# A change to a kernel

A Trainium2 kernel in raw Bass. Each change is traced through the code before it is run; then its result is given, and at the end why.

## The inputs

From the reference program:

~~~python
kernel_name = 'mk_conv_attn_hybrid_d2_conv_nchw512_r4_4478a4'
~~~

The reference program's inputs, by name, type and shape:

~~~text
x: float32 [2, 128, 16, 16]
L0_conv_log_A: float32 [16]
L0_conv_dt_w: float32 [16]
L0_conv_dt_b: float32 []
L0_conv_ln_w: float32 [16, 16]
L0_conv_ln_b: float32 [16, 16]
L1_attn_w_qkv: float32 [384, 128]
L1_attn_w_out: float32 [128, 128]
L1_attn_b_out: float32 [128]
~~~

## The kernel

This version passes the check below. Parts that the changes do not touch are left out, as marked.

~~~python
import math
from contextlib import ExitStack
import concourse.bass as bass
from concourse import mybir
F32 = mybir.dt.float32
F16 = mybir.dt.float16
BF16 = mybir.dt.bfloat16
U32 = mybir.dt.uint32
I32 = mybir.dt.int32
ALU = mybir.AluOpType
ACT = mybir.ActivationFunctionType
AX_X = mybir.AxisListType.X
P = 128
B, C, HW = 2, 128, 256
D = 16
HALVES = HW // P
NT = B * HALVES
ROWS = P // D
GROUP = C // 32
HEADS, HD = 8, 16
HG = 4
NG = B * HEADS // HG
VW = 32
EPS = 1e-5
DECAY = -math.log(0.9)
LO, OUT_LO, SHL, SHR = 16, 32, 39, 40
WIN = 4
LN_EXP_SET = 6
WARM_Z, WARM_SCAN, WARM_MAX, WARM_PV, WARM_OUT = 1, 5, 2, 8, 7
SHIFT_UNIT = 256.0
def conv_attn_ffn(nc, x, log_A, dt_w, dt_b, ln_w, ln_b, w_qkv, w_out, b_out, out):
    with ExitStack() as ctx:
        def sb(name, shape, dt=F32):
            return ctx.enter_context(nc.sbuf_tensor(name, shape, dt))
        def sem(name):
            return ctx.enter_context(nc.semaphore(name))
        x_sb = sb("x_sb", [P, B, HW])
        wqkv_sb = sb("wqkv_sb", [P, 3, P])
        wout_sb = sb("wout_sb", [P, P])
        wout_pad = sb("wout_pad", [P, 2, HG, VW])
        params = sb("params", [5, P])
        loga_bc = sb("loga_bc", [P, D])
        dtb_bc = sb("dtb_bc", [P, 1])
        bout_bc = sb("bout_bc", [P, P])
        wT = sb("wT", [P, 3, P])
        woutT = sb("woutT", [P, 2, P])
        pcol = sb("pcol", [P, 5])
        dtw_blocks = sb("dtw_blocks", [P, ROWS])
        exp_loga = sb("exp_loga", [P, D])
        ident = sb("ident", [P, P])
        ident16 = sb("ident16", [P, P], F16)
        group_avg = sb("group_avg", [P, P])
        row_mask = sb("row_mask", [P, ROWS])
        qmk = sb("qmk", [P, HW], F16)
        index_less_16 = sb("index_less_16", [P, D])
        iota_i = sb("iota_i", [P, D])
        cst = sb("cst", [P, B, 6])
        cmv = sb("cmv", [P, B, 3])
        gmv = sb("gmv", [P, B, 3])
        negvar = sb("negvar", [P, B])
        rs_in = sb("rs_in", [P, 2, B])
        rs_ln = sb("rs_ln", [P, 2, B])
        rs = sb("rs", [P, 2, B])
        one_s = sb("one_s", [P, B])
        neg_ms = sb("neg_ms", [P, B])
        xh = sb("xh", [P, B, HW])
        y0 = sb("y0", [P, B, HW])
        xn = sb("xn", [P, NT, C])
        sp_abs = sb("sp_abs", [P, B, D])
        sp_exp = sb("sp_exp", [P, B, D])
        sp_ln = sb("sp_ln", [P, B, D])
        sp_relu = sb("sp_relu", [P, B, D])
        sp_sum = sb("sp_sum", [P, B, D])
        sp_a = sb("sp_a", [P, B, D])
        decay = sb("decay", [P, B, D, D])
        hs = sb("hs", [P, NT, C])
        t1 = sb("t1", [P, NT, C])
        t1b = sb("t1b", [P, NT, C])
# ... lines 79 to 88 left out
        v_aug = sb("v_aug", [P, NT, HEADS, VW])
# ... lines 90 to 94 left out
        on = sb("on", [P, NG, HW // VW, VW])
# ... lines 96 to 117 left out
        y_sb = sb("y_sb", [P, B, HW])
        ps = ctx.enter_context(nc.psum_tensor("ps", [P, 8, 512], F32))
        xhT_ps, aT_ps, y0T_ps = ps[:, 0:2, 0:HW], ps[:, 2:6:2, 0:HW], ps[:, 3:6:2, 0:HW]
        w_ps = ps[:, 6, :]
        g_ps = ps[:, 7, 0:6].rearrange("p (b k) -> p b k", k=3)
        pcol_ps = ps[:, 5, 0:5]
        z_ps = [ps[:, 7, HW:HW + D], ps[:, 1, HW:HW + D]]
        xtT_ps = ps[:, 0:2, 0:HW]
        qkv_ps = ps[:, 2:6, :]
        stacks_ps = [ps[:, bank, :].bitcast(F16).rearrange("p (o a t) -> p o a t", o=2, a=2) for bank in (6, 7, 6, 6)]
        s1_ps = [ps[:, 0, :], ps[:, 1, :]]
        s2_ps = [ps[:, 2:4, :], ps[:, 4:6, :]]
        woutT_ps = ps[:, 7, 0:2 * P]
        mT_ps = ps[:, 7, 0:HW // 2].bitcast(F16)
        pv_ps = [ps[:, bank, 0:HW] for bank in (6, 6, 6, 7)]
        proj_ps = [ps[:, 0, 0:HW].rearrange("p (t c) -> p t c", c=C), ps[:, 0:2, HW:HW + C]]
        y_ps = [ps[:, 4, 0:HW].rearrange("p (t c) -> p t c", c=C), ps[:, 4:6, HW:HW + C]]
        s_x = sem("x_in")
        s_wqkv, s_wout, s_params, s_bc = sem("wqkv_in"), sem("wout_in"), sem("params_in"), sem("bc_in")
        s_ident, s_gavg, s_consts, s_pad = sem("ident"), sem("gavg"), sem("consts"), sem("pads")
        s_pool = sem("pool_step")
        s_dve = sem("dve_step")
        s_act = sem("act_step")
        s_gst, s_gps, s_rsin, s_rs = sem("gstats"), sem("gavg_done"), sem("rs_in"), sem("rs_ready")
        s_y0c, s_xh, s_y0 = sem("y0_coefs"), sem("xh_ready"), sem("y0_ready")
        s_xhT, s_y0T, s_pcolT, s_wTp = sem("xhT_done"), sem("y0T_done"), sem("pcolT_done"), sem("wT_done")
        s_pcol, s_dtw, s_wT, s_ela = sem("pcol_ready"), sem("dtw_ready"), sem("wT_ready"), sem("expA_ready")
        s_xnv, s_xna, s_z = sem("xn_dve"), sem("xn_act"), sem("z_done")
        s_warm = sem("warm_ready")
        s_scan, s_tst = sem("scan_done"), sem("tstats_ready")
        s_abs = sem("abs_ready")
        s_spl, s_spa, s_dec, s_aT = sem("softplus_ln"), sem("softplus_a"), sem("decay_ready"), sem("aT_done")
        s_t1, s_tmv, s_trs, s_xt = sem("t1_ready"), sem("tvar_ready"), sem("trs_ready"), sem("xt_ready")
        s_xtTp, s_xtT, s_qkv = sem("xtT_done"), sem("xtT_ready"), sem("qkv_done")
        s_hi, s_v, s_lo = sem("hi_ready"), sem("v_ready"), sem("lo_ready")
        s_stacks, s_even, s_odd = sem("stacks_done"), sem("even_stacks"), sem("odd_stacks")
        s_s1, s_max, s_mp, s_mT = sem("s1_done"), sem("max_ready"), sem("mparts_ready"), sem("mT_done")
        s_mre, s_mro = sem("even_shifts"), sem("odd_shifts")
        s_s2, s_exp, s_pv, s_oT = sem("s2_done"), sem("exp_done"), sem("pv_done"), sem("oT_ready")
# ... lines 157 to 164 left out
        def twice(v):
            return v.rearrange("p (h d) -> p h d", d=HD).unsqueeze(2).broadcast_to([P, HEADS, 2, HD])
        def tiles(b):
            return range(HALVES * b, HALVES * (b + 1))
        def group_stacks(g, e):
            b, pair = g // 2, 2 * (g % 2)
            return stacks[:].rearrange("p o (a e) t -> p o a e t", e=2)[:, :, pair:pair + 2, e, HW * b:HW * (b + 1)]
        @block.sync
        def _(sp):
            xv = x.rearrange("b c h w -> c b (h w)")
            sp.dma_start(x_sb[:], xv).then_inc(s_x, 16)
            sp.dma_start(wqkv_sb[:], w_qkv.rearrange("(k p) h -> p k h", p=P)).then_inc(s_wqkv, 16)
            sp.dma_start(wout_sb[:], w_out).then_inc(s_wout, 16)
            yv = out.rearrange("b c h w -> c b (h w)")
            for b in range(B):
                sp.wait_ge(s_y[b], (1, HALVES)[b])
                sp.dma_start(yv[:, b, :], y_sb[:, b, :]).then_inc(s_out, 16)
            sp.wait_ge(s_out, 16 * B)
        @block.gpsimd
        def _(pool):
            given = {}
            def link(*many, s=s_pool):
                for ins in many:
                    given[s] = given.get(s, 0) + 1
                    ins.then_inc(s, 1)
                pool.wait_ge(s, given[s])
            link(pool.memset(ident[:], 0.0))
            link(pool.memset(group_avg[:], 1.0 / GROUP))
# ... lines 193 to 198 left out
            link(pool.affine_select(out=gv, in_=gv, compare_op=ALU.is_ge, fill=0.0, base=GROUP - 1,
                               pattern=[[GROUP, P // GROUP], [0, GROUP]], channel_multiplier=-1), s=s_gavg)
            link(pool.affine_select(out=row_mask[:], in_=row_mask[:], compare_op=ALU.is_ge, fill=0.0, base=0,
                                    pattern=[[-D, ROWS]], channel_multiplier=1))
            link(pool.affine_select(out=row_mask[:], in_=row_mask[:], compare_op=ALU.is_ge, fill=0.0, base=D - 1,
                               pattern=[[D, ROWS]], channel_multiplier=-1), s=s_gavg)
            pool.wait_ge(s_ident, 1)
            link(pool.tensor_copy(ident16[:], ident[:]), s=s_consts)
            qv, kv = (m.rearrange("p (g a e) t -> p g a e t", a=2, e=2) for m in (qT, kT))
            for e in range(2):
                free = slice(P // 2 * (1 - e), P // 2 * (2 - e))
                link(pool.memset(kT.rearrange("p (a e) t -> p a e t", e=2)[free, :, e, :], 0.0))
                if e == 0:
                    pool.wait_ge(s_xnv, HALVES)
                for a in range(2):
                    row = P // 2 * (1 - e) + VW * a
                    link(pool.memset(kv[row:row + 2, :, a, e, :], SHIFT_UNIT), s=s_pad)
                link(pool.memset(qT.rearrange("p (a e) t -> p a e t", e=2)[free, :, e, :], 0.0), s=s_pad)
            link(pool.memset(v_aug[:], 0.0))
            link(pool.memset(v_aug[:, :, :, HD:HD + 1], 1.0), s=s_pad)
            link(pool.memset(mparts[:], 0.0), s=s_pad)
            link(pool.iota(qmk[:], pattern=[[1, HW]], base=0, channel_multiplier=-1,
                           allow_small_or_imprecise_dtypes=True))
            link(pool.tensor_scalar(qmk[:], qmk[:], 0.0, 0.0, ALU.max, ALU.add), s=s_consts)
            link(pool.memset(wout_pad[:], 0.0))
            pool.wait_ge(s_wout, 16)
            pool.tensor_copy(wout_pad[:].rearrange("p g j w -> p (g j) w")[:, :, 0:HD],
                             wout_sb[:].rearrange("p (h d) -> p h d", d=HD)).then_inc(s_wpad, 1)
            link(pool.iota(iota_i[:], pattern=[[1, D]], base=0, channel_multiplier=0,
                      allow_small_or_imprecise_dtypes=True), s=s_consts)
            link(pool.iota(index_less_16[:], pattern=[[1, D]], base=-D, channel_multiplier=0,
                      allow_small_or_imprecise_dtypes=True), s=s_consts)
            pool.wait_ge(s_bc, 48)
            for b in range(B):
                pool.wait_ge(s_t1, b + 1)
                for t in tiles(b):
                    pool.tensor_tensor(t1b[:, t, :], t1[:, t, :], bout_bc[:], ALU.add).then_inc(s_t1b, 1)
            for g in range(NG - 1):
                pool.wait_ge(s_rsum, g + 1)
# ... lines 238 to 240 left out
            for t in range(NT):
                pool.wait_ge(s_xf, t + 1)
                pool.tensor_tensor(t3[:, t, :], t2[:, t, :], xf[:, t, :], ALU.add).then_inc(s_t2xf, 1)
        @block.scalar
        def _(act):
# ... lines 246 to 251 left out
            act.dma_start(params[4:5, :].rearrange("p (r d) -> p r d", d=D),
                          dt_w.rearrange("(a r d) -> a r d", a=1, r=1).broadcast_to([1, ROWS, D]))\
               .then_inc(s_params, 16)
            act.dma_start(loga_bc[:], log_A.rearrange("(a d) -> a d", a=1).broadcast_to([P, D])).then_inc(s_bc, 16)
            act.dma_start(dtb_bc[:], dt_b.broadcast_to([P, 1])).then_inc(s_bc, 16)
            act.dma_start(bout_bc[:], b_out.rearrange("(a d) -> a d", a=1).broadcast_to([P, P])).then_inc(s_bc, 16)
            steps = [0]
            def link(ins):
                steps[0] += 1
                ins.then_inc(s_act, 1)
                act.wait_ge(s_act, steps[0])
            act.wait_ge(s_rsin, 1)
            link(act.activation(rs_ln[:], rs_in[:], ACT.Ln))
            act.activation(rs[:], rs_ln[:], ACT.Exp, scale=-0.5).then_inc(s_rs, 1)
            act.wait_ge(s_y0c, 2)
            def y0_part(b):
                act.activation(y0[:, b, :], x_sb[:, b, :], ACT.Identity, bias=neg_ms[:, b:b + 1],
                               scale=one_s[:, b:b + 1]).then_inc(s_y0, 1)
            y0_part(0)
            act.wait_ge(s_pcol, 1)
            act.wait_ge(s_xhT, 2)
            for h in range(HALVES):
                act.activation(xn[:, HALVES + h, :], xhT_ps[:, 1, P * h:P * (h + 1)], ACT.Identity,
                               bias=pcol[:, 2 + h:3 + h], scale=pcol[:, h:h + 1]).then_inc(s_xna, 1)
            act.wait_ge(s_bc, 48)
            act.activation(exp_loga[:], loga_bc[:], ACT.Exp).then_inc(s_ela, 1)
            for b in range(B):
                act.wait_ge(s_z, b + 1)
                act.activation(sp_abs[:, b, :], z_ps[b], ACT.Abs, bias=dtb_bc[:]).then_inc(s_abs, 1)
                act.wait_ge(s_abs, b + 1)
                link(act.activation(sp_exp[:, b, :], sp_abs[:, b, :], ACT.Exp, scale=-1.0))
                act.activation(sp_ln[:, b, :], sp_exp[:, b, :], ACT.Ln, bias=1.0).then_inc(s_spl, 1)
                if b == 0:
                    y0_part(1)
                act.wait_ge(s_spa, b + 1)
                act.activation(decay[:, b, :, :], sp_a[:, b, :].unsqueeze(2).broadcast_to([P, D, D]),
                               ACT.Exp, scale=-1.0).then_inc(s_dec, 1)
            act.wait_ge(s_wTp, 1)
            act.mul(wT[:, 0, :], w_ps[:, 0:P], 1.0 / (math.sqrt(HD) * DECAY)).then_inc(s_wT, 1)
            act.copy(wT[:, 1:3, :], w_ps[:, P:3 * P].rearrange("p (k h) -> p k h", k=2)).then_inc(s_wT, 1)
            def by_channel(b):
                act.wait_ge(s_xtTp, b + 1)
                act.copy(xtT[:, HW * b:HW * (b + 1)], xtT_ps[:, b, :]).then_inc(s_xtT, 1)
            for b in range(B):
                act.wait_ge(s_tmv, 2 * b + 2)
# ... lines 297 to 301 left out
            def high_parts(t):
                act.wait_ge(s_qkv, t + 1)
                act.copy(q_parts[:, t, :, 0, :, :], twice(qkv_ps[:, t, 0:P])).then_inc(s_hi, 1)
                act.copy(k_parts[:, t, :, :, 0, :], twice(qkv_ps[:, t, P:2 * P])).then_inc(s_hi, 1)
            def v_part(t):
                act.wait_ge(s_lo, 2 * t + 2)
                if t == 0:
                    act.wait_ge(s_pad, 7)
                act.copy(v_aug[:, t, :, 0:HD],
                         qkv_ps[:, t, 2 * P:3 * P].rearrange("p (h d) -> p h d", d=HD)).then_inc(s_v, 1)
            def even_stacks(g):
                act.wait_ge(s_stacks, g + 1)
                act.copy(group_stacks(g, 0)[0:P // 2], stacks_ps[g][0:P // 2]).then_inc(s_even, 1)
            def even_shifts(g):
                act.wait_ge(s_mT, g + 1)
                act.copy(qT.rearrange("p (a e) t -> p a e t", e=2)[P // 2:P, 2 * (g % 2):2 * (g % 2) + 2, 0,
                                                                      HW * (g // 2):HW * (g // 2 + 1)],
                         mT_ps[P // 2:P, :].unsqueeze(1).broadcast_to([P // 2, 2, HW])).then_inc(s_mre, 1)
            def token_scale(b):
                act.wait_ge(s_fmv, 2 * b + 2)
                link(act.activation(fln[:, 2 * b:2 * b + 2], fmv[:, 2 * b:2 * b + 2, 1], ACT.Ln, bias=EPS))
                act.activation(frs[:, 2 * b:2 * b + 2], fln[:, 2 * b:2 * b + 2], ACT.Exp, scale=-0.5)\
                   .then_inc(s_frs, 1)
            def exponentials(c):
                act.wait_ge(s_s2, c + 1)
                act.activation(probs[:, 2 * c:2 * c + 2, :, :].rearrange("p h k q -> p (h k q)"),
                               s2_ps[c % 2].rearrange("p a n -> p (a n)"), ACT.Exp, scale=DECAY)\
                   .then_inc(s_exp, 1)
# ... lines 330 to 338 left out
            act.wait_ge(s_wo, 1)
            act.copy(woutT[:].rearrange("p g c -> p (g c)"), woutT_ps).then_inc(s_woT, 1)
            v_part(2)
            v_part(3)
# ... lines 343 to 354 left out
            act.wait_ge(s_yT, HALVES)
            act.copy(y_sb[:, 0, :].rearrange("p (t c) -> p t c", c=P), y_ps[0]).then_inc(s_y[0], 1)
            act.wait_ge(s_yT, HALVES + 1)
            act.copy(y_sb[:, 1, 0:P], y_ps[1][:, 0, :]).then_inc(s_y[1], 1)
        @block.vector
        def _(dve):
            steps = [0]
            def link(*many):
                for ins in many:
                    steps[0] += 1
                    ins.then_inc(s_dve, 1)
                dve.wait_ge(s_dve, steps[0])
            dve.memset(warm[:], 0.0).then_inc(s_warm, 1)
            dve.wait_ge(s_x, 16)
            link(*[dve.bn_stats(cst[:, b, :], x_sb[:, b, :]) for b in range(B)])
            link(*[dve.bn_aggr(cmv[:, b, 0:2], cst[:, b, :]) for b in range(B)])
            for b in range(B):
                dve.scalar_tensor_tensor(cmv[:, b, 2:3], cmv[:, b, 0:1], cmv[:, b, 0:1], cmv[:, b, 1:2],
                                         ALU.mult, ALU.add).then_inc(s_gst, 1)
            dve.wait_ge(s_gps, 1)
            link(dve.tensor_copy(gmv[:], g_ps))
            link(*[dve.scalar_tensor_tensor(negvar[:, b:b + 1], gmv[:, b, 0:1], gmv[:, b, 0:1], gmv[:, b, 2:3],
                                            ALU.mult, ALU.subtract) for b in range(B)])
            link(dve.tensor_scalar(rs_in[:, 0, :], negvar[:], -1.0, EPS, ALU.mult, ALU.add))
            dve.scalar_tensor_tensor(rs_in[:, 1, :], rs_in[:, 0, :], EPS, cmv[:, :, 1], ALU.mult, ALU.add)\
               .then_inc(s_rsin, 1)
            dve.wait_ge(s_pcolT, 1)
            dve.tensor_copy(pcol[:], pcol_ps).then_inc(s_pcol, 1)
            dve.wait_ge(s_pcol, 1)
            dve.wait_ge(s_gavg, 2)
            dve.tensor_scalar(dtw_blocks[:], row_mask[:], pcol[:, 4:5], None, ALU.mult).then_inc(s_dtw, 1)
            dve.wait_ge(s_rs, 1)
            for b in range(B):
                dve.tensor_scalar(xh[:, b, :], x_sb[:, b, :], cmv[:, b, 0:1], rs[:, 1, b:b + 1],
                                  ALU.subtract, ALU.mult).then_inc(s_xh, 1)
                if b == 0:
                    dve.tensor_scalar(one_s[:], rs[:, 0, :], 1.0, None, ALU.add).then_inc(s_y0c, 1)
                    dve.scalar_tensor_tensor(neg_ms[:], gmv[:, :, 0], -1.0, rs[:, 0, :], ALU.mult, ALU.mult)\
                       .then_inc(s_y0c, 1)
            dve.wait_ge(s_xhT, 1)
            for h in range(HALVES):
                dve.tensor_scalar(xn[:, h, :], xhT_ps[:, 0, P * h:P * (h + 1)], pcol[:, h:h + 1], pcol[:, 2 + h:3 + h],
                                  ALU.mult, ALU.add).then_inc(s_xnv, 1)
            dve.wait_ge(s_bc, 48)
            for b in range(B):
                dve.wait_ge(s_abs, b + 1)
                link(dve.tensor_scalar(sp_relu[:, b, :], z_ps[b], dtb_bc[:], 0.0, ALU.add, ALU.max))
                dve.wait_ge(s_spl, b + 1)
                link(dve.tensor_tensor(sp_sum[:, b, :], sp_relu[:, b, :], sp_ln[:, b, :], ALU.add))
                dve.wait_ge(s_ela, 1)
                dve.tensor_tensor(sp_a[:, b, :], sp_sum[:, b, :], exp_loga[:], ALU.mult).then_inc(s_spa, 1)
            def scan(b):
                dve.wait_ge(s_aT, b + 1)
                dve.wait_ge(s_xna if b else s_xnv, 2)
                for t in tiles(b):
                    dve.tensor_tensor_scan(hs[:, t, :], aT_ps[:, b, P * (t % 2):P * (t % 2 + 1)], xn[:, t, :], 0.0,
                                           ALU.mult, ALU.add).then_inc(s_scan, 1)
            def add_y0(b):
                dve.wait_ge(s_y0T, b + 1)
                dve.wait_ge(s_scan, 2 * b + 2)
                dve.tensor_tensor(t1[:, 2 * b:2 * b + 2, :], y0T_ps[:, b, :].rearrange("p (t c) -> p t c", c=C),
                                  hs[:, 2 * b:2 * b + 2, :], ALU.add).then_inc(s_t1, 1)
                dve.wait_ge(s_t1, b + 1)
                for t in tiles(b):
                    dve.bn_stats(tst[:, t, :], t1[:, t, :]).then_inc(s_tst, 1)
            def aggregate(b):
                for t in tiles(b):
                    dve.wait_ge(s_tst, t + 1)
                    dve.bn_aggr(tmv[:, t, :], tst[:, t, :]).then_inc(s_tmv, 1)
            def norm_tokens(b):
                dve.wait_ge(s_trs, b + 1)
                dve.wait_ge(s_tmv, 2 * b + 2)
                for t in tiles(b):
                    dve.tensor_scalar(xt[:, t, :], t1[:, t, :], tmv[:, t, 0:1], trs[:, t:t + 1],
                                      ALU.subtract, ALU.mult).then_inc(s_xt, 1)
            scan(0)
            add_y0(0)
# ... lines 432 to 437 left out
            def low_parts(t):
                dve.wait_ge(s_hi, 2 * t + 2)
                dve.tensor_tensor(q_parts[:, t, :, 1, :, :], twice(qkv_ps[:, t, 0:P]), q_parts[:, t, :, 0, :, :],
                                  ALU.subtract).then_inc(s_lo, 1)
                dve.tensor_tensor(k_parts[:, t, :, :, 1, :], twice(qkv_ps[:, t, P:2 * P]), k_parts[:, t, :, :, 0, :],
                                  ALU.subtract).then_inc(s_lo, 1)
            def odd_stacks(g):
                dve.wait_ge(s_stacks, g + 1)
                dve.tensor_copy(group_stacks(g, 1)[P // 2:P], stacks_ps[g][P // 2:P]).then_inc(s_odd, 1)
            def odd_shifts(g):
                dve.wait_ge(s_mT, g + 1)
                dve.tensor_copy(qT.rearrange("p (a e) t -> p a e t", e=2)[0:P // 2, 2 * (g % 2):2 * (g % 2) + 2, 1,
                                                                             HW * (g // 2):HW * (g // 2 + 1)],
                                mT_ps[0:P // 2, :].unsqueeze(1).broadcast_to([P // 2, 2, HW])).then_inc(s_mro, 1)
            def by_query(g):
                dve.wait_ge(s_pv, g + 1)
                dve.transpose(pvq[:, g, :, :].rearrange("p a w -> p (a w)"), pv_ps[g]).then_inc(s_pvq, 1)
            def invert(g):
                dve.wait_ge(s_pvq, g + 1)
                dve.reciprocal(rsum[:, g, :], pvq[:, g, :, HD]).then_inc(s_rsum, 1)
            def normalise(g):
                dve.wait_ge(s_rsum, g + 1)
                dve.tensor_tensor(on[:, g, :, :], pvq[:, g, :, :],
                                  rsum[:, g, :].unsqueeze(2).broadcast_to([P, HW // VW, VW]), ALU.mult)\
                   .then_inc(s_on, 1)
            def by_dim(g):
                dve.wait_ge(s_on, g + 1)
                dve.transpose(oT[:, g, :], on[:, g, :, :].rearrange("p a w -> p (a w)")).then_inc(s_oT, 1)
            def residual(b):
                dve.wait_ge(s_proj, b + 1)
                dve.wait_ge(s_t1b, 2 * b + 2)
                dve.tensor_tensor(t2[:, 2 * b:2 * b + 2, :], proj_ps[b],
                                  t1b[:, 2 * b:2 * b + 2, :], ALU.add).then_inc(s_t2, 1)
            def token_stats(b):
                dve.wait_ge(s_t2, b + 1)
                link(*[dve.bn_stats(fst[:, t, :], t2[:, t, :]) for t in tiles(b)])
                for t in tiles(b):
                    dve.bn_aggr(fmv[:, t, :], fst[:, t, :]).then_inc(s_fmv, 1)
            def token_norm(b):
                dve.wait_ge(s_frs, b + 1)
                dve.wait_ge(s_fmv, 2 * b + 2)
                for t in tiles(b):
                    dve.tensor_scalar(xf[:, t, :], t2[:, t, :], fmv[:, t, 0:1], frs[:, t:t + 1],
                                      ALU.subtract, ALU.mult).then_inc(s_xf, 1)
            def find_channels(b):
                ts = slice(HALVES * b, HALVES * (b + 1))
# ... lines 484 to 494 left out
            def look_up(b):
                ts = slice(HALVES * b, HALVES * (b + 1))
                link(*[dve.tensor_scalar(amt[:, t:t + 1], idx[:, t, 2:3], sgn[:, t:t + 1], 16.0, ALU.mult, ALU.add)
                       for t in tiles(b)],
                     dve.scalar_tensor_tensor(val[:, ts], idx[:, ts, 1], 16.0, idx[:, ts, 0], ALU.mult, ALU.add))
                link(dve.tensor_tensor(shifted[:, ts], val[:, ts], amt[:, ts], ALU.logical_shift_left))
                link(*[dve.tensor_scalar(nib[:, ts, k], shifted[:, ts], 16 + 4 * k, 15, ALU.logical_shift_right,
                                         ALU.bitwise_and) for k in range(2)])
                link(dve.tensor_tensor(eq[:, ts, :, :],
                                       iota_i[:].unsqueeze(1).unsqueeze(1).broadcast_to([P, HALVES, 2, D]),
                                       nib[:, ts, :].unsqueeze(3).broadcast_to([P, HALVES, 2, D]), ALU.is_equal))
            def add_outputs(b):
                dve.wait_ge(s_t2xf, HALVES * (b + 1))
                for k in range(2):
                    for t in tiles(b):
                        if k == 1:
                            dve.wait_ge(s_add, t + 1)
                        window = t3[:, t, OUT_LO + WIN * k:OUT_LO + WIN * k + D]
                        dve.scalar_tensor_tensor(window, eq[:, t, k, :], twos[:, t:t + 1], window, ALU.mult, ALU.add)\
                           .then_inc((s_add, s_t3[b])[k], 1)
            def largest(h):
# ... lines 516 to 518 left out
                dve.tensor_reduce(negmax[:, g, :, quadrant], s1_ps[h % 2].rearrange("p (q k) -> p q k", q=HALVES),
                                  AX_X, ALU.max, negate=True).then_inc(s_max, 1)
                if h % HG == HG - 1:
                    dve.wait_ge(s_max, h + 1)
                    if g == 0:
                        dve.wait_ge(s_pad, 8)
                    parts = [mparts[:, g, :, :, i] for i in range(2)]
                    link(dve.tensor_scalar(parts[0], negmax[:, g, :, :], 1 / SHIFT_UNIT, None, ALU.mult))
                    dve.scalar_tensor_tensor(parts[1], negmax[:, g, :, :], 1 / SHIFT_UNIT, parts[0],
                                             ALU.mult, ALU.subtract).then_inc(s_mp, 1)
            low_parts(0)
            low_parts(1)
# ... lines 531 to 585 left out
        def _(pe):
            pe.wait_ge(s_gavg, 2)
            pe.wait_ge(s_gst, B)
            pe.matmul(g_ps, group_avg[:], cmv[:], start=True, stop=True).then_inc(s_gps, 1)
            pe.wait_ge(s_ident, 1)
            pe.wait_ge(s_params, 48)
            pe.transpose(pcol_ps, params[:], ident[0:5, 0:5]).then_inc(s_pcolT, 1)
            pe.wait_ge(s_wqkv, 16)
            for k in range(3):
                last = pe.transpose(w_ps[:, P * k:P * (k + 1)], wqkv_sb[:, k, :], ident[:])
            last.then_inc(s_wTp, 1)
            def keep_warm(n, bank=0):
                for _ in range(n):
                    pe.matmul(ps[:, bank, :], warm[:, 0:P], warm[:], start=True, stop=True)
            for b in range(B):
                pe.wait_ge(s_xh, b + 1)
                for h in range(HALVES):
                    last = pe.transpose(xhT_ps[:, b, P * h:P * (h + 1)], xh[:, b, P * h:P * (h + 1)],
                                        ident[:])
                last.then_inc(s_xhT, 1)
            pe.wait_ge(s_dtw, 1)
            for b, s_xn in enumerate((s_xnv, s_xna)):
                for h in range(HALVES):
                    pe.wait_ge(s_xn, h + 1 if b == 0 else HALVES)
                    last = pe.matmul(z_ps[b][:, ROWS * h:ROWS * (h + 1)], xn[:, 2 * b + h, :], dtw_blocks[:],
                                     start=True, stop=True)
                last.then_inc(s_z, 1)
            for b in range(B):
                pe.wait_ge(s_y0, b + 1)
                for h in range(HALVES):
                    last = pe.transpose(y0T_ps[:, b, P * h:P * (h + 1)], y0[:, b, P * h:P * (h + 1)],
                                        ident[:])
                last.then_inc(s_y0T, 1)
            def decays_by_token(b):
                pe.wait_ge(s_dec, b + 1)
                for h in range(HALVES):
                    last = pe.transpose(aT_ps[:, b, P * h:P * (h + 1)],
                                        decay[:, b, ROWS * h:ROWS * (h + 1), :].rearrange("p r c -> p (r c)"), ident[:])
                last.then_inc(s_aT, 1)
            decays_by_token(0)
            pe.wait_ge(s_warm, 1)
            keep_warm(WARM_Z)
            decays_by_token(1)
            keep_warm(WARM_SCAN)
            def by_channel(b):
                for t in tiles(b):
                    pe.wait_ge(s_xt, t + 1)
                    last = pe.transpose(xtT_ps[:, b, P * (t % 2):P * (t % 2 + 1)], xt[:, t, :], ident[:])
                last.then_inc(s_xtTp, 1)
            def qkv(t):
                b = t // HALVES
                pe.wait_ge(s_wT, 2)
                pe.wait_ge(s_t1, b + 1)
                pe.wait_ge(s_xtT, b + 1)
                pe.matmul(qkv_ps[:, t, 0:3 * P], xtT[:, P * t:P * (t + 1)],
                          wT[:, 0:3, :].rearrange("p k h -> p (k h)"), start=True, stop=True).then_inc(s_qkv, 1)
            by_channel(0)
            qkv(0)
# ... lines 644 to 646 left out
            def transpose_stacks(g):
# ... lines 648 to 652 left out
                for o, parts in enumerate((q_parts, k_parts)):
                    for a in range(2):
                        for t in range(HALVES):
                            h = HG * (g % 2) + 2 * a
                            last = pe.transpose(stacks_ps[g][:, o, a, P * t:P * (t + 1)],
                                                parts[:, 2 * b + t, h:h + 2, :, :, :]
                                                .rearrange("p h i j d -> p (h i j d)"), ident16[:])
                last.then_inc(s_stacks, 1)
            def transpose_wout():
                pe.wait_ge(s_wpad, 1)
                pe.wait_ge(s_even, 2)
                pe.wait_ge(s_odd, 2)
                for g in range(2):
                    last = pe.transpose(woutT_ps[:, P * g:P * (g + 1)],
                                        wout_pad[:, g, :, :].rearrange("p j w -> p (j w)"), ident[:])
                last.then_inc(s_wo, 1)
            def scores_by_query(h):
                b, e = h // HEADS, h % HEADS
                pe.wait_ge(s_even, h // HG + 1)
                pe.wait_ge(s_odd, h // HG + 1)
                if h == 0:
                    pe.wait_ge(s_pad, 6)
                if h >= 2:
                    pe.wait_ge(s_max, h - 1)
                for t in range(HALVES):
                    last = pe.matmul(s1_ps[h % 2][:, HW * t:HW * (t + 1)],
                                     qT[:, e, HW * b + P * t:HW * b + P * (t + 1)],
                                     kT[:, e, HW * b:HW * (b + 1)], start=True, stop=True)
                last.then_inc(s_s1, 1)
            def shift_rows(g):
                pe.wait_ge(s_mp, g + 1)
                if g == 0:
                    pe.wait_ge(s_woT, 1)
                else:
                    pe.wait_ge(s_mre, g)
                    pe.wait_ge(s_mro, g)
                for t in range(HALVES):
                    last = pe.transpose(mT_ps[:, P * t:P * (t + 1)],
                                        mparts[:, g, t, :, :].rearrange("p h w -> p (h w)"), ident16[:])
                last.then_inc(s_mT, 1)
            def scores_by_key(h):
                c, b, e = h // 2, h // HEADS, h % HEADS
                pe.wait_ge(s_mre if h % 2 == 0 else s_mro, h // HG + 1)
                if h % 2 == 0:
                    if c >= 2:
# ... lines 698 to 707 left out
                if h % 2 == 1:
                    last.then_inc(s_s2, 1)
            def values(g, t):
                b = g // 2
# ... lines 712 to 724 left out
                if t == HALVES - 1:
                    last.then_inc(s_pv, 1)
            def project(b):
                if b == 0:
# ... lines 729 to 734 left out
                for t, g in steps:
                    pe.wait_ge(s_oT, 2 * b + g + 1)
                    last = pe.matmul(proj_ps[b][:, t, :], oT[:, 2 * b + g, P * t:P * (t + 1)], woutT[:, g, :],
                                     start=(g == 0), stop=(g == 1))
                last.then_inc(s_proj, 1)
            def output(b):
                pe.wait_ge(s_t3[b], HALVES)
                if b == 0:
                    pe.wait_ge(s_exp, B * HEADS // 2)
                else:
                    pe.wait_ge(s_y[0], 1)
                for t in range(HALVES):
                    pe.transpose(y_ps[b][:, t, :], t3[:, 2 * b + t, :], ident[:]).then_inc(s_yT, 1)
            transpose_stacks(0)
            transpose_stacks(1)
# ... lines 750 to 793 left out
_INS = ["x", "L0_conv_log_A", "L0_conv_dt_w", "L0_conv_dt_b", "L0_conv_ln_w", "L0_conv_ln_b",
        "L1_attn_w_qkv", "L1_attn_w_out", "L1_attn_b_out"]
_OUTS = [((2, 128, 16, 16), "float32")]
def kernel(**inputs):
# ... lines 798 to 803 left out
    for name in _INS:
# ... lines 805 to 808 left out
        args.append(nc.dram_tensor(f"in_{name}_dram", a.shape, _mybir.dt.from_np(a.dtype), kind="ExternalInput").ap())
    for i, (shape, dtype) in enumerate(_OUTS):
        dt = _mybir.dt.from_np(_np.dtype(dtype))
        args.append(nc.dram_tensor(f"out_{i}_dram", shape, dt, kind="ExternalOutput").ap())
# ... lines 813 to 816 left out
~~~

## The check

Each version is built for the chip and then run in the instruction-level simulator with its race detector on. The run must end, and the outputs must be finite and agree with the reference within bounds. A version can fail by a data race, a semaphore race, a deadlock, NaN or inf, wrong values, a read of memory that it has not written, or a refusal by the build. The simulator fills memory that was never written with NaN and refuses most reads of bytes that still belong to an earlier tile.

## Change 1, to the kernel above

~~~diff
--- before.py
+++ after.py
@@ -28,6 +28,7 @@
 LN_EXP_SET = 6
 WARM_Z, WARM_SCAN, WARM_MAX, WARM_PV, WARM_OUT = 1, 5, 2, 8, 7
 SHIFT_UNIT = 256.0
+SP_CAP = 30.0
 def conv_attn_ffn(nc, x, log_A, dt_w, dt_b, ln_w, ln_b, w_qkv, w_out, b_out, out):
     with ExitStack() as ctx:
         def sb(name, shape, dt=F32):
@@ -46,6 +47,8 @@
         woutT = sb("woutT", [P, 2, P])
         pcol = sb("pcol", [P, 5])
         dtw_blocks = sb("dtw_blocks", [P, ROWS])
+        wdb = sb("wdb", [P, 2 * HALVES, ROWS])
+        kb = sb("kb", [P, D])
         exp_loga = sb("exp_loga", [P, D])
         ident = sb("ident", [P, P])
         ident16 = sb("ident16", [P, P], F16)
@@ -62,14 +65,18 @@
         rs_ln = sb("rs_ln", [P, 2, B])
         rs = sb("rs", [P, 2, B])
         one_s = sb("one_s", [P, B])
-        neg_ms = sb("neg_ms", [P, B])
-        xh = sb("xh", [P, B, HW])
+        gm_s = sb("gm_s", [P, B])
+        xc = sb("xc", [P, B, HW])
+        xcT = sb("xcT", [P, B, HW])
+        negmu = sb("negmu", [P, B])
+        ones = sb("ones", [P, P])
+        diag = sb("diag", [P, B, P])
         y0 = sb("y0", [P, B, HW])
         xn = sb("xn", [P, NT, C])
-        sp_abs = sb("sp_abs", [P, B, D])
+        sp_z = sb("sp_z", [P, B, D])
+        sp_min = sb("sp_min", [P, B, D])
         sp_exp = sb("sp_exp", [P, B, D])
         sp_ln = sb("sp_ln", [P, B, D])
-        sp_relu = sb("sp_relu", [P, B, D])
         sp_sum = sb("sp_sum", [P, B, D])
         sp_a = sb("sp_a", [P, B, D])
         decay = sb("decay", [P, B, D, D])
@@ -121,7 +128,9 @@
         w_ps = ps[:, 6, :]
         g_ps = ps[:, 7, 0:6].rearrange("p (b k) -> p b k", k=3)
         pcol_ps = ps[:, 5, 0:5]
-        z_ps = [ps[:, 7, HW:HW + D], ps[:, 1, HW:HW + D]]
+        xcT_ps = ps[:, 2:6:2, 0:HW]
+        z_ps = [ps[:, 3, HW + D * b:HW + D * (b + 1)] for b in range(B)]
+        kb_ps = ps[:, 5, HW:HW + D]
         xtT_ps = ps[:, 0:2, 0:HW]
         qkv_ps = ps[:, 2:6, :]
         stacks_ps = [ps[:, bank, :].bitcast(F16).rearrange("p (o a t) -> p o a t", o=2, a=2) for bank in (6, 7, 6, 6)]
@@ -139,13 +148,15 @@
         s_dve = sem("dve_step")
         s_act = sem("act_step")
         s_gst, s_gps, s_rsin, s_rs = sem("gstats"), sem("gavg_done"), sem("rs_in"), sem("rs_ready")
-        s_y0c, s_xh, s_y0 = sem("y0_coefs"), sem("xh_ready"), sem("y0_ready")
+        s_negmu, s_xcv, s_xca, s_y0 = sem("negmu"), sem("xc_dve"), sem("xc_act"), sem("y0_ready")
+        s_xcTp, s_xcT, s_diag, s_kb = sem("xcT_done"), [sem(f"xcT{b}_ready") for b in range(B)], sem("diag_ready"), sem("kb_done")
+        s_ones, s_zr = sem("ones_ready"), sem("z_ready")
         s_xhT, s_y0T, s_pcolT, s_wTp = sem("xhT_done"), sem("y0T_done"), sem("pcolT_done"), sem("wT_done")
         s_pcol, s_dtw, s_wT, s_ela = sem("pcol_ready"), sem("dtw_ready"), sem("wT_ready"), sem("expA_ready")
         s_xnv, s_xna, s_z = sem("xn_dve"), sem("xn_act"), sem("z_done")
         s_warm = sem("warm_ready")
         s_scan, s_tst = sem("scan_done"), sem("tstats_ready")
-        s_abs = sem("abs_ready")
+        s_min = sem("z_capped")
         s_spl, s_spa, s_dec, s_aT = sem("softplus_ln"), sem("softplus_a"), sem("decay_ready"), sem("aT_done")
         s_t1, s_tmv, s_trs, s_xt = sem("t1_ready"), sem("tvar_ready"), sem("trs_ready"), sem("xt_ready")
         s_xtTp, s_xtT, s_qkv = sem("xtT_done"), sem("xtT_ready"), sem("qkv_done")
@@ -204,6 +215,24 @@
                                pattern=[[D, ROWS]], channel_multiplier=-1), s=s_gavg)
             pool.wait_ge(s_ident, 1)
             link(pool.tensor_copy(ident16[:], ident[:]), s=s_consts)
+            link(pool.memset(v_aug[:], 0.0))
+            link(pool.memset(v_aug[:, :, :, HD:HD + 1], 1.0), s=s_pad)
+            pool.wait_ge(s_pcol, 1)
+            link(pool.tensor_scalar(dtw_blocks[:], row_mask[:], pcol[:, 4:5], 0.0, ALU.mult, ALU.add))
+            pool.tensor_tensor(wdb[:], dtw_blocks[:].unsqueeze(1).broadcast_to([P, 2 * HALVES, ROWS]),
+                               pcol[:, 0:4].unsqueeze(2).broadcast_to([P, 2 * HALVES, ROWS]), ALU.mult)\
+                .then_inc(s_dtw, 1)
+            pool.wait_ge(s_rs, 1)
+            for b in range(B):
+                pool.tensor_scalar(diag[:, b, :], ident[:], rs[:, 1, b:b + 1], 0.0, ALU.mult, ALU.add)\
+                    .then_inc(s_diag, 1)
+            pool.tensor_scalar(one_s[:], rs[:, 0, :], 1.0, 0.0, ALU.add, ALU.add).then_inc(s_pool, 1)
+            given[s_pool] += 1
+            link(pool.tensor_tensor(gm_s[:], gmv[:, :, 0], rs[:, 0, :], ALU.mult))
+            for b in range(B):
+                pool.tensor_scalar(y0[:, b, :], x_sb[:, b, :], one_s[:, b:b + 1], gm_s[:, b:b + 1],
+                                   ALU.mult, ALU.subtract).then_inc(s_y0, 1)
+            pool.wait_ge(s_y0, B)
             qv, kv = (m.rearrange("p (g a e) t -> p g a e t", a=2, e=2) for m in (qT, kT))
             for e in range(2):
                 free = slice(P // 2 * (1 - e), P // 2 * (2 - e))
@@ -214,8 +243,6 @@
                     row = P // 2 * (1 - e) + VW * a
                     link(pool.memset(kv[row:row + 2, :, a, e, :], SHIFT_UNIT), s=s_pad)
                 link(pool.memset(qT.rearrange("p (a e) t -> p a e t", e=2)[free, :, e, :], 0.0), s=s_pad)
-            link(pool.memset(v_aug[:], 0.0))
-            link(pool.memset(v_aug[:, :, :, HD:HD + 1], 1.0), s=s_pad)
             link(pool.memset(mparts[:], 0.0), s=s_pad)
             link(pool.iota(qmk[:], pattern=[[1, HW]], base=0, channel_multiplier=-1,
                            allow_small_or_imprecise_dtypes=True))
@@ -260,32 +287,29 @@
                 steps[0] += 1
                 ins.then_inc(s_act, 1)
                 act.wait_ge(s_act, steps[0])
+            act.wait_ge(s_negmu, 1)
+            act.activation(xc[:, 1, :], x_sb[:, 1, :], ACT.Identity, bias=negmu[:, 1:2]).then_inc(s_xca, 1)
+            act.wait_ge(s_pcolT, 1)
+            act.copy(pcol[:], pcol_ps).then_inc(s_pcol, 1)
+            act.wait_ge(s_xcTp, 1)
+            act.copy(xcT[:, 0, :], xcT_ps[:, 0, :]).then_inc(s_xcT[0], 1)
             act.wait_ge(s_rsin, 1)
             link(act.activation(rs_ln[:], rs_in[:], ACT.Ln))
             act.activation(rs[:], rs_ln[:], ACT.Exp, scale=-0.5).then_inc(s_rs, 1)
-            act.wait_ge(s_y0c, 2)
-            def y0_part(b):
-                act.activation(y0[:, b, :], x_sb[:, b, :], ACT.Identity, bias=neg_ms[:, b:b + 1],
-                               scale=one_s[:, b:b + 1]).then_inc(s_y0, 1)
-            y0_part(0)
+            act.wait_ge(s_bc, 48)
+            act.activation(exp_loga[:], loga_bc[:], ACT.Exp).then_inc(s_ela, 1)
+            act.wait_ge(s_min, 1)
+            link(act.activation(sp_exp[:], sp_min[:], ACT.Exp))
+            act.activation(sp_ln[:], sp_exp[:], ACT.Ln, bias=1.0).then_inc(s_spl, 1)
+            act.wait_ge(s_spa, 1)
+            for b in range(B):
+                act.activation(decay[:, b, :, :], sp_a[:, b, :].unsqueeze(2).broadcast_to([P, D, D]),
+                               ACT.Exp, scale=-1.0).then_inc(s_dec, 1)
             act.wait_ge(s_pcol, 1)
             act.wait_ge(s_xhT, 2)
             for h in range(HALVES):
                 act.activation(xn[:, HALVES + h, :], xhT_ps[:, 1, P * h:P * (h + 1)], ACT.Identity,
                                bias=pcol[:, 2 + h:3 + h], scale=pcol[:, h:h + 1]).then_inc(s_xna, 1)
-            act.wait_ge(s_bc, 48)
-            act.activation(exp_loga[:], loga_bc[:], ACT.Exp).then_inc(s_ela, 1)
-            for b in range(B):
-                act.wait_ge(s_z, b + 1)
-                act.activation(sp_abs[:, b, :], z_ps[b], ACT.Abs, bias=dtb_bc[:]).then_inc(s_abs, 1)
-                act.wait_ge(s_abs, b + 1)
-                link(act.activation(sp_exp[:, b, :], sp_abs[:, b, :], ACT.Exp, scale=-1.0))
-                act.activation(sp_ln[:, b, :], sp_exp[:, b, :], ACT.Ln, bias=1.0).then_inc(s_spl, 1)
-                if b == 0:
-                    y0_part(1)
-                act.wait_ge(s_spa, b + 1)
-                act.activation(decay[:, b, :, :], sp_a[:, b, :].unsqueeze(2).broadcast_to([P, D, D]),
-                               ACT.Exp, scale=-1.0).then_inc(s_dec, 1)
             act.wait_ge(s_wTp, 1)
             act.mul(wT[:, 0, :], w_ps[:, 0:P], 1.0 / (math.sqrt(HD) * DECAY)).then_inc(s_wT, 1)
             act.copy(wT[:, 1:3, :], w_ps[:, P:3 * P].rearrange("p (k h) -> p k h", k=2)).then_inc(s_wT, 1)
@@ -306,7 +330,7 @@
             def v_part(t):
                 act.wait_ge(s_lo, 2 * t + 2)
                 if t == 0:
-                    act.wait_ge(s_pad, 7)
+                    act.wait_ge(s_pad, 1)
                 act.copy(v_aug[:, t, :, 0:HD],
                          qkv_ps[:, t, 2 * P:3 * P].rearrange("p (h d) -> p h d", d=HD)).then_inc(s_v, 1)
             def even_stacks(g):
@@ -365,12 +389,15 @@
                     ins.then_inc(s_dve, 1)
                 dve.wait_ge(s_dve, steps[0])
             dve.memset(warm[:], 0.0).then_inc(s_warm, 1)
+            dve.memset(ones[:], 1.0).then_inc(s_ones, 1)
             dve.wait_ge(s_x, 16)
             link(*[dve.bn_stats(cst[:, b, :], x_sb[:, b, :]) for b in range(B)])
             link(*[dve.bn_aggr(cmv[:, b, 0:2], cst[:, b, :]) for b in range(B)])
+            dve.tensor_scalar(negmu[:], cmv[:, :, 0], -1.0, None, ALU.mult).then_inc(s_negmu, 1)
             for b in range(B):
                 dve.scalar_tensor_tensor(cmv[:, b, 2:3], cmv[:, b, 0:1], cmv[:, b, 0:1], cmv[:, b, 1:2],
                                          ALU.mult, ALU.add).then_inc(s_gst, 1)
+            dve.tensor_scalar(xc[:, 0, :], x_sb[:, 0, :], cmv[:, 0, 0:1], None, ALU.subtract).then_inc(s_xcv, 1)
             dve.wait_ge(s_gps, 1)
             link(dve.tensor_copy(gmv[:], g_ps))
             link(*[dve.scalar_tensor_tensor(negvar[:, b:b + 1], gmv[:, b, 0:1], gmv[:, b, 0:1], gmv[:, b, 2:3],
@@ -378,31 +405,30 @@
             link(dve.tensor_scalar(rs_in[:, 0, :], negvar[:], -1.0, EPS, ALU.mult, ALU.add))
             dve.scalar_tensor_tensor(rs_in[:, 1, :], rs_in[:, 0, :], EPS, cmv[:, :, 1], ALU.mult, ALU.add)\
                .then_inc(s_rsin, 1)
-            dve.wait_ge(s_pcolT, 1)
-            dve.tensor_copy(pcol[:], pcol_ps).then_inc(s_pcol, 1)
-            dve.wait_ge(s_pcol, 1)
-            dve.wait_ge(s_gavg, 2)
-            dve.tensor_scalar(dtw_blocks[:], row_mask[:], pcol[:, 4:5], None, ALU.mult).then_inc(s_dtw, 1)
+            dve.wait_ge(s_xcTp, 2)
+            dve.tensor_copy(xcT[:, 1, :], xcT_ps[:, 1, :]).then_inc(s_xcT[1], 1)
+            dve.wait_ge(s_bc, 48)
+            dve.wait_ge(s_kb, 1)
+            link(dve.tensor_scalar(kb[:], kb_ps, dtb_bc[:], None, ALU.add))
             dve.wait_ge(s_rs, 1)
-            for b in range(B):
-                dve.tensor_scalar(xh[:, b, :], x_sb[:, b, :], cmv[:, b, 0:1], rs[:, 1, b:b + 1],
-                                  ALU.subtract, ALU.mult).then_inc(s_xh, 1)
-                if b == 0:
-                    dve.tensor_scalar(one_s[:], rs[:, 0, :], 1.0, None, ALU.add).then_inc(s_y0c, 1)
-                    dve.scalar_tensor_tensor(neg_ms[:], gmv[:, :, 0], -1.0, rs[:, 0, :], ALU.mult, ALU.mult)\
-                       .then_inc(s_y0c, 1)
-            dve.wait_ge(s_xhT, 1)
-            for h in range(HALVES):
+            dve.wait_ge(s_z, B)
+            for b in range(B):
+                last = dve.scalar_tensor_tensor(sp_z[:, b, :], z_ps[b], rs[:, 1, b:b + 1], kb[:], ALU.mult, ALU.add)
+                last.then_inc(s_zr, 1)
+            dve.wait_ge(s_zr, B)
+            dve.tensor_scalar(sp_min[:], sp_z[:], SP_CAP, None, ALU.min).then_inc(s_min, 1)
+            def norm_channels(h):
+                dve.wait_ge(s_pcol, 1)
+                dve.wait_ge(s_xhT, 1)
                 dve.tensor_scalar(xn[:, h, :], xhT_ps[:, 0, P * h:P * (h + 1)], pcol[:, h:h + 1], pcol[:, 2 + h:3 + h],
                                   ALU.mult, ALU.add).then_inc(s_xnv, 1)
-            dve.wait_ge(s_bc, 48)
-            for b in range(B):
-                dve.wait_ge(s_abs, b + 1)
-                link(dve.tensor_scalar(sp_relu[:, b, :], z_ps[b], dtb_bc[:], 0.0, ALU.add, ALU.max))
-                dve.wait_ge(s_spl, b + 1)
-                link(dve.tensor_tensor(sp_sum[:, b, :], sp_relu[:, b, :], sp_ln[:, b, :], ALU.add))
-                dve.wait_ge(s_ela, 1)
-                dve.tensor_tensor(sp_a[:, b, :], sp_sum[:, b, :], exp_loga[:], ALU.mult).then_inc(s_spa, 1)
+            norm_channels(0)
+            dve.wait_ge(s_spl, 1)
+            link(dve.tensor_tensor(sp_sum[:], sp_z[:], sp_ln[:], ALU.max))
+            dve.wait_ge(s_ela, 1)
+            dve.tensor_tensor(sp_a[:], sp_sum[:], exp_loga[:].unsqueeze(1).broadcast_to([P, B, D]), ALU.mult)\
+               .then_inc(s_spa, 1)
+            norm_channels(1)
             def scan(b):
                 dve.wait_ge(s_aT, b + 1)
                 dve.wait_ge(s_xna if b else s_xnv, 2)
@@ -590,27 +616,34 @@
             pe.wait_ge(s_ident, 1)
             pe.wait_ge(s_params, 48)
             pe.transpose(pcol_ps, params[:], ident[0:5, 0:5]).then_inc(s_pcolT, 1)
-            pe.wait_ge(s_wqkv, 16)
-            for k in range(3):
-                last = pe.transpose(w_ps[:, P * k:P * (k + 1)], wqkv_sb[:, k, :], ident[:])
-            last.then_inc(s_wTp, 1)
             def keep_warm(n, bank=0):
                 for _ in range(n):
                     pe.matmul(ps[:, bank, :], warm[:, 0:P], warm[:], start=True, stop=True)
-            for b in range(B):
-                pe.wait_ge(s_xh, b + 1)
+            for b, s_xc in enumerate((s_xcv, s_xca)):
+                pe.wait_ge(s_xc, 1)
                 for h in range(HALVES):
-                    last = pe.transpose(xhT_ps[:, b, P * h:P * (h + 1)], xh[:, b, P * h:P * (h + 1)],
+                    last = pe.transpose(xcT_ps[:, b, P * h:P * (h + 1)], xc[:, b, P * h:P * (h + 1)],
                                         ident[:])
-                last.then_inc(s_xhT, 1)
+                last.then_inc(s_xcTp, 1)
             pe.wait_ge(s_dtw, 1)
-            for b, s_xn in enumerate((s_xnv, s_xna)):
+            pe.wait_ge(s_ones, 1)
+            pe.matmul(kb_ps, ones[:], wdb[:, HALVES:2 * HALVES, :].rearrange("p h r -> p (h r)"),
+                      start=True, stop=True).then_inc(s_kb, 1)
+            for b in range(B):
+                pe.wait_ge(s_xcT[b], 1)
                 for h in range(HALVES):
-                    pe.wait_ge(s_xn, h + 1 if b == 0 else HALVES)
-                    last = pe.matmul(z_ps[b][:, ROWS * h:ROWS * (h + 1)], xn[:, 2 * b + h, :], dtw_blocks[:],
+                    last = pe.matmul(z_ps[b][:, ROWS * h:ROWS * (h + 1)], xcT[:, b, P * h:P * (h + 1)], wdb[:, h, :],
                                      start=True, stop=True)
                 last.then_inc(s_z, 1)
             for b in range(B):
+                pe.wait_ge(s_diag, b + 1)
+                for h in range(HALVES):
+                    last = pe.matmul(xhT_ps[:, b, P * h:P * (h + 1)], xc[:, b, P * h:P * (h + 1)], diag[:, b, :],
+                                     start=True, stop=True)
+                last.then_inc(s_xhT, 1)
+            def y0_by_token(b):
+                pe.wait_ge(s_zr, B)
+                pe.wait_ge(s_pcol, 1)
                 pe.wait_ge(s_y0, b + 1)
                 for h in range(HALVES):
                     last = pe.transpose(y0T_ps[:, b, P * h:P * (h + 1)], y0[:, b, P * h:P * (h + 1)],
@@ -622,11 +655,17 @@
                     last = pe.transpose(aT_ps[:, b, P * h:P * (h + 1)],
                                         decay[:, b, ROWS * h:ROWS * (h + 1), :].rearrange("p r c -> p (r c)"), ident[:])
                 last.then_inc(s_aT, 1)
+            y0_by_token(0)
             decays_by_token(0)
             pe.wait_ge(s_warm, 1)
-            keep_warm(WARM_Z)
+            keep_warm(WARM_Z, 7)
             decays_by_token(1)
-            keep_warm(WARM_SCAN)
+            y0_by_token(1)
+            pe.wait_ge(s_wqkv, 16)
+            for k in range(3):
+                last = pe.transpose(w_ps[:, P * k:P * (k + 1)], wqkv_sb[:, k, :], ident[:])
+            last.then_inc(s_wTp, 1)
+            keep_warm(WARM_SCAN, 7)
             def by_channel(b):
                 for t in tiles(b):
                     pe.wait_ge(s_xt, t + 1)
@@ -671,7 +710,7 @@
                 pe.wait_ge(s_even, h // HG + 1)
                 pe.wait_ge(s_odd, h // HG + 1)
                 if h == 0:
-                    pe.wait_ge(s_pad, 6)
+                    pe.wait_ge(s_pad, 7)
                 if h >= 2:
                     pe.wait_ge(s_max, h - 1)
                 for t in range(HALVES):
~~~

### Trace

**Step 1. Hunks in order.**
- Constants: `SP_CAP = 30.0`.
- Buffers: adds `wdb`, `kb`, `gm_s`, `xc`, `xcT`, `negmu`, `ones`, `diag`, `sp_z`, `sp_min`; removes `neg_ms`, `xh`, `sp_abs`, `sp_relu`.
- PSUM: `xcT_ps` takes banks 2 and 4 (also `aT_ps`); both `z_ps` go to bank 3 columns 256 to 287; `kb_ps` to bank 5 columns 256 to 271.
- Semaphores: `s_y0c`, `s_xh`, `s_abs` go; `s_negmu`, `s_xcv`, `s_xca`, `s_xcTp`, `s_xcT[0..1]`, `s_diag`, `s_kb`, `s_ones`, `s_zr`, `s_min` come.
- gpsimd: `v_aug` memsets move earlier; it gains `dtw_blocks`, `wdb`, `diag`, `one_s`, `gm_s`, `y0`.
- scalar: `xc[:,1]`, the `pcol` copy, `xcT[:,0]`; softplus over both batches; `v_part` waits `s_pad` 1.
- vector: `ones`, `negmu`, `xc[:,0]`, `xcT[:,1]`, `kb`, `sp_z`, `sp_min`, `norm_channels`.
- tensor: transposes of `xc`, `kb` matmul, z from `xcT`, `xhT` by `diag`, `y0_by_token`, weight transposes later, warm matmuls into bank 7; `scores_by_query` waits `s_pad` 7.

**Step 2. `s_pad` counts.** Old order: e=0 gives 3, e=1 gives 6, `v_aug` ones 7, `mparts` 8. New order: `v_aug` ones 1, e=0 gives 4, e=1 gives 7, `mparts` 8. `v_part` at 1 sees both `v_aug` memsets, since the zero fill is linked before the ones. `scores_by_query` at 7 sees all the kT/qT fills. `dve.wait_ge(s_pad, 8)` still means `mparts`. The counts agree.

**Step 3. Is the algebra of z kept?** Formerly xn = xh·ln_w + ln_b, and z = xnᵀ·`dtw_blocks`. `wdb[:, h]` for h = 0, 1 is `dtw_blocks` times `pcol[:, h]` (scale); for h = 2, 3 it uses `pcol[:, h]` too (bias). The `kb` matmul takes `ones` [128,128] and `wdb[:, 2:4]` as 16 columns, so every channel row holds the bias sum, columns 0..7 for half 0 and 8..15 for half 1. That matches `z_ps[b][:, 8h:8h+8]`. `sp_z` = z·rs[:,1,b] + kb, with rs per channel, the output partition. The value equals the old z plus `dt_b`, which `kb` adds.

**Step 4. xhT and y0.** `matmul(xhT_ps, xc[:, b, half], diag)` gives out[token, c] = xc[c, token]·rs[c], the old transposed xh. y0 = x·(1+rs0) − gmean·rs0, the old Identity with `neg_ms`. Both keep their values.

**Step 5. Softplus.** min(z,30), exp, ln(1+·), then max with z. Below 30 the log is at or above z up to rounding; above 30 z wins. Exp(30) is about 1e13 in fp32, finite. No inf or NaN arises here.

**Step 6. gpsimd dependencies.** `row_mask` was linked on `s_gavg`; `pcol` arrives through `pool.wait_ge(s_pcol, 1)`. `dtw_blocks` is linked before `wdb` reads it. `diag` reads `ident` (after `s_ident` 1) and `rs` (after `s_rs` 1). `one_s` increments `s_pool` and `given[s_pool] += 1` records it; the following link on `gm_s` waits for the sum, so both are complete before `y0` reads them. `gmv` reaches this engine through `s_rsin` then `s_rs`. `x_sb` is ordered likewise. No operand is in PSUM, which the Trainium skill's GPSIMD page forbids. Shapes [P,4,8] match in `wdb`.

Can `s_y0` or `s_diag` at 1 be met by the second instruction? The GPSIMD page says an instruction completes when all eight cores are done, and each core takes the next one after its own share; the second cannot complete before the first. The wait at b+1 holds.

**Step 7. scalar and vector dependencies.** `negmu` follows the linked `bn_aggr`; scalar waits `s_negmu` 1. Its `xc[:, 1]` and vector's `xc[:, 0]` are separate columns. `pcol` has one writer, scalar, after `s_pcolT`; `norm_channels`, the scalar xn loop and gpsimd each wait `s_pcol`. `kb` is linked before `sp_z`. `sp_min` waits `s_zr` 2. `sp_exp` is linked before `sp_ln`. `sp_sum` waits `s_spl`, is linked, and `sp_a` waits `s_ela`. `decay` waits `s_spa` 1 for both batches, and `sp_a` now holds both. Each new read has its waiting line.

**Step 8. PSUM banks 2 and 4.** PE writes bank 2 for `xc` batch 0, then bank 4. Scalar reads bank 2 after `s_xcTp` 1 while PE fills bank 4: different banks. Vector reads bank 4 after 2. `decays_by_token` rewrites both; PE earlier waited `s_xcT[0]` and `s_xcT[1]` for the z matmuls, so both reads are done.

**Step 9. Bank 3.** Four z matmuls each with `start=True` on separate columns; the PSUM page says only bits are cleared, not data, and none accumulates. Vector starts reading only at `s_z` 2. Then `y0T` batch 0 rewrites bank 3 after `pe.wait_ge(s_zr, B)`. No overlap.

**Step 10. Bank 5.** Scalar reads `pcol_ps`; does the `kb` matmul collide? PE waits `s_dtw`, which gpsimd gives only after `s_pcol`. Ordered. `y0T` batch 1 overwrites the bank after `s_zr` 2, and vector had waited for `kb`'s completion before those instructions. Ordered too.

**Step 11. Banks 0, 1, 6, 7.** xhT batch 0 is read by vector in bank 0, batch 1 by scalar in bank 1. The two warm runs that could now meet those reads target bank 7. Its earlier reader, `gmv`, finished before `rs`, hence before `s_dec`. `by_channel` writes bank 0 after `s_xt`, which follows `norm_channels(1)`; bank 1 follows `scan(1)` with `s_xna` 2. Bank 6 receives the weights later and scalar still waits `s_wTp`. Stacks in banks 6 and 7 come later; `transpose_stacks` is partly left out and is not judged here.

**Step 12. Is there a cycle?** Vector reaches `s_negmu`, `s_gst`, `s_xcv`; scalar gives `s_xca`, `s_pcol`; PE gives `s_gps`, `s_xcTp` 2. gpsimd gives `s_dtw`; vector gives `s_rsin` before waiting `s_xcTp` 2. Scalar gives `s_xcT[0]` then `s_rs`. PE gives `s_kb`, `s_z` 2; vector gives `s_zr`, `s_min`. PE's xhT needs `s_diag`, which follows `s_rs`. Vector passes `norm_channels(0)`; scalar gives `s_spl` without needing xhT; vector gives `s_spa`, then scalar `s_dec` 2. PE takes `y0T` 0, aT 0, aT 1, `y0T` 1, weights. gpsimd's `s_xnv` 2 comes from `norm_channels(1)`, needing nothing later of gpsimd. Every wait is reachable.

**Step 13. Remaining places.** Removed names appear in no printed line afterwards. SBUF growth is around 4 KiB per partition, small. Matmul operands are fp32 in SBUF, outputs lie within one bank.

**Step 14. Weighing.** No fault was found. The riskiest new access is `y0T` batch 0 overwriting bank 3 where z lived, closed by `pe.wait_ge(s_zr, B)`; next is `kb_ps` beside `pcol_ps`, closed by `pool.wait_ge(s_pcol, 1)`. The forecast is that the version passes, with left-out lines the remaining doubt.

Verdict before the run: it passes the check (chance of passing: 88 in 100).

### Result

The version passed the check. It also gave the right result on a Trainium2 chip.

## Why change 1 passed

A near version failed with a data race:

~~~text
RaceCondition: Serialization hazard (Pool instruction with Q7 core 4 writing SBUF partitions 64-79 then Pool instruction with Q7 core 0 writing SBUF partitions 64-79): the earlier instruction is Pool instruction #24 and engine Pool is only synchronized with Pool instructions through #22 when the current instruction issues; two Q7 cores both reading, or both writing, the same 16 SBUF partitions at the same time can corrupt data and hang the Pool engine (seen on trn2 hardware). Make the Pool engine wait for the earlier instruction's completion before it issues the current one.
Earlier instruction:
[cut]
~~~

From that version to this one:

~~~diff
--- before.py
+++ after.py
@@ -233,4 +233,5 @@
                 pool.tensor_scalar(y0[:, b, :], x_sb[:, b, :], one_s[:, b:b + 1], gm_s[:, b:b + 1],
                                    ALU.mult, ALU.subtract).then_inc(s_y0, 1)
+            pool.wait_ge(s_y0, B)
             qv, kv = (m.rearrange("p (g a e) t -> p g a e t", a=2, e=2) for m in (qT, kT))
             for e in range(2):
@@ -330,5 +331,5 @@
                 act.wait_ge(s_lo, 2 * t + 2)
                 if t == 0:
-                    act.wait_ge(s_pad, 7)
+                    act.wait_ge(s_pad, 1)
                 act.copy(v_aug[:, t, :, 0:HD],
                          qkv_ps[:, t, 2 * P:3 * P].rearrange("p (h d) -> p h d", d=HD)).then_inc(s_v, 1)
@@ -658,5 +659,5 @@
             decays_by_token(0)
             pe.wait_ge(s_warm, 1)
-            keep_warm(WARM_Z)
+            keep_warm(WARM_Z, 7)
             decays_by_token(1)
             y0_by_token(1)
@@ -665,5 +666,5 @@
                 last = pe.transpose(w_ps[:, P * k:P * (k + 1)], wqkv_sb[:, k, :], ident[:])
             last.then_inc(s_wTp, 1)
-            keep_warm(WARM_SCAN)
+            keep_warm(WARM_SCAN, 7)
             def by_channel(b):
                 for t in tiles(b):
@@ -710,5 +711,5 @@
                 pe.wait_ge(s_odd, h // HG + 1)
                 if h == 0:
-                    pe.wait_ge(s_pad, 6)
+                    pe.wait_ge(s_pad, 7)
                 if h >= 2:
                     pe.wait_ge(s_max, h - 1)
~~~

The easiest place to break is on the Pool engine, between the two new `y0` `tensor_scalar` instructions and the first kT fill. The `y0` writes cover all 128 partitions from start 0, so core 4 writes 64-79. With e = 0, `free` is `slice(64, 128)`, so the memset of kT starts at partition 64 and core 0 writes 64-79. Different tensors do not help: the hazard lies in two cores working the same 16 partitions.

The `y0` instructions only increment `s_y0`; unlike the `link` calls they make Pool wait for nothing. `pool.wait_ge(s_y0, B)` makes Pool wait for both before the kT memset issues.

The near version lacked that line. Its message reports core 4, then core 0, writing 64-79, with Pool synchronized only through #22 while #24 was outstanding. Likely #24 is the second `y0` and #22 the linked `gm_s`; the message as shown does not name the pair.

The message states the rule: wait for the earlier instruction before another core writes the same partitions. The Trainium skill's GPSIMD page supports the ground: consecutive Pool instructions are not a barrier between cores. In the earlier passing kernel the same memset followed the linked `ident16` copy, whose wait protected it. This version also gave the right result on a chip.

The trace in hindsight. Steps 8 to 12, on PSUM reuse and on cycles, carried the forecast, and the pass bears them out. The real risk was missed: step 6 checked the data dependencies and semaphore counts of the new Pool instructions, but never compared the start partitions of neighbours, and `pool.wait_ge(s_y0, B)` is not mentioned. Step 14 ranked bank 3 as riskiest, while the run of the near version points to the `y0` writes followed by the kT memset at partition 64. Step 11 left `transpose_stacks` unjudged because its lines are partly left out; the pass met no fault there.

To carry over. When unwaited Pool instructions are inserted before a Pool instruction whose operand starts at another partition, check for a Pool wait on their completion between the two, even when they touch different tensors.
